# A change to a kernel

A Trainium2 kernel in Tile for eight cores. Each change is traced through the code before it is run; then its result is given, and at the end why.

## The inputs

From the reference program:

~~~python
kernel_name = 'mk_seq_preln_d1_jaxref_r4_a699bd'
~~~

The reference program's inputs, by name, type and shape, before any split over the cores:

~~~text
L0_attn_x: bfloat16 [8, 1024, 256]
L0_attn_w_qkva: bfloat16 [768, 256]
L0_attn_gamma: bfloat16 [256]
L0_ffn_router_w: bfloat16 [256, 8]
L0_ffn_w0_kernel: bfloat16 [8, 256, 1368]
L0_ffn_w1_kernel: bfloat16 [8, 256, 1368]
L0_ffn_wo_kernel: bfloat16 [8, 1368, 256]
~~~

## The kernel

This version passes the check below.

~~~python
from contextlib import ExitStack
import concourse.bass as bass
import concourse.tile as tile
from concourse import mybir
from concourse.libnrt import (
    PhysicalAddress,
    get_dma_mask_from_physical,
    logical_to_physical_core_id,
)
F32 = mybir.dt.float32
F32R = mybir.dt.float32r
F16 = mybir.dt.float16
BF16 = mybir.dt.bfloat16
I32 = mybir.dt.int32
U32 = mybir.dt.uint32
U16 = mybir.dt.uint16
ALU = mybir.AluOpType
ACTF = mybir.ActivationFunctionType
ET = mybir.EngineType
X = mybir.AxisListType.X
T = 1024
D = 256
H = 1368
E = 8
C = 256
KT = T // 128
HC = 11
LN_EPS = 1e-5
W = 138
def input_shard_spec():
    return {"L0_attn_x": (("core_a", "core_b", "hbm"), None, None)}
def chunk_rows(c):
    return 128 if c < 10 else H - 1280
def kernel(tc, ins, outs):
    nc = tc.nc
    x_d = ins["L0_attn_x"]
    wq_d = ins["L0_attn_w_qkva"]
    gm_d = ins["L0_attn_gamma"]
    rw_d = ins["L0_ffn_router_w"]
    w0_d = ins["L0_ffn_w0_kernel"]
    w1_d = ins["L0_ffn_w1_kernel"]
    wo_d = ins["L0_ffn_wo_kernel"]
    out = outs[0]
    with (
        tc.sbuf_pool(name="const", bufs=1) as cp,
        tc.sbuf_pool(name="wts", bufs=5) as wp,
        tc.sbuf_pool(name="big", bufs=1) as bp,
        tc.psum_pool(name="ps", bufs=1) as pp,
        ExitStack() as ctx,
    ):
        xs = bp.tile([128, KT, D], BF16, name="xs")
        xr = x_d[0].rearrange("(k p) d -> p k d", p=128)
        wq = bp.tile([128, 6, D], BF16, name="wq")
        for q in range(4):
            eng = nc.sync if q % 2 == 0 else nc.scalar
            if q == 2:
                eng.dma_start(out=wq[:], in_=wq_d[:, :].rearrange("(c p) d -> p c d", p=128))
            eng.dma_start(out=xs[:, 2 * q : 2 * q + 2, :], in_=xr[:, 2 * q : 2 * q + 2, :])
        rwb = cp.tile([128, 2, E], BF16, name="rwb")
        nc.gpsimd.dma_start(out=rwb[:], in_=rw_d[:, :].rearrange("(p j) e -> p j e", j=2))
        gm = cp.tile([128, 2], F32, name="gm")
        nc.gpsimd.dma_start(out=gm[:], in_=gm_d[:].rearrange("(p j) -> p j", j=2))
        w0s, w1s, wos = [], [], []
        def load_expert(e):
            w0 = wp.tile([128, 2, H], BF16, name="w0")
            w1 = wp.tile([128, 2, H], BF16, name="w1")
            wo = wp.tile([128, HC, D], BF16, name="wo")
            if e == 0:
                nc.gpsimd.tensor_copy(w0[0:1, 0, 0:1], xs[0:1, 7, 0:1])
                nc.gpsimd.tensor_copy(w1[0:1, 0, 0:1], xs[0:1, 7, 0:1])
            nc.sync.dma_start(out=w0[:], in_=w0_d[e].rearrange("(p j) h -> p j h", j=2))
            nc.sync.dma_start(out=w1[:], in_=w1_d[e].rearrange("(p j) h -> p j h", j=2))
            nc.sync.dma_start(out=wo[:, 0:10, :], in_=wo_d[e, 0:1280, :].rearrange("(c p) m -> p c m", p=128))
            nc.sync.dma_start(out=wo[0 : H - 1280, 10, :], in_=wo_d[e, 1280:H, :])
            w0s.append(w0)
            w1s.append(w1)
            wos.append(wo)
        xn = bp.tile([128, T, 2], BF16, name="xn")
        x1td = bp.tile([128, KT, D], F32, name="x1td")
        accd = tc.dram_tile([T + 256, D], F32, name="accd")
        mv = cp.tile([128, KT, 2], F32, name="mv")
        mv2 = cp.tile([128, KT, 2], F32, name="mv2")
        rstd = cp.tile([128, KT], F32, name="rstd")
        lg = cp.tile([128, KT, W - 128], F32, name="lg")
        oh = cp.tile([128, 2, KT, E], BF16, name="oh")
        mx = cp.tile([128, KT, 8], F32, name="mx")
        ix = cp.tile([128, KT, 8], U32, name="ix")
        ec = cp.tile([128, 2, KT], F32, name="ec")
        idx = cp.tile([128, E, 16], U16, name="idx")
        tg = cp.tile([128, 3, 24], F32, name="tg")
        sidx = cp.tile([128, 24], U32, name="sidx")
        region = ExitStack()
        region.enter_context(tc.manual_schedule(engines={ET.PE, ET.Activation, ET.DVE, ET.Pool}))
        with (
            tc.sbuf_pool(name="att", bufs=1) as ap_,
            tc.sbuf_pool(name="att2", bufs=2) as ap2,
        ):
            warm = cp.tile([128, 512], BF16, name="warm")
            nc.vector.memset(warm[:], 0.0)
            one = cp.tile([128, 1], F32, name="one")
            nc.vector.memset(one[:], 1.0)
            dummy = cp.tile([128, 4], F32, name="dummy")
            nc.scalar.activation(dummy[:, 0:1], one[:], ACTF.Sigmoid)
            mhalf = cp.tile([128, KT], F32, name="mhalf")
            nc.vector.memset(mhalf[:], -0.5)
            ones256 = cp.tile([128, 128], BF16, name="ones256")
            nc.vector.memset(ones256[:], 1.0 / D)
            onesb = cp.tile([128, 128], BF16, name="onesb")
            nc.vector.memset(onesb[:], 1.0)
            seven = cp.tile([128, 128], BF16, name="seven")
            nc.vector.memset(seven[:], -7.5 / 128)
            ib = cp.tile([128, 2, W], BF16, name="ib")
            idb = ib[:, 0, 0:128]
            nc.gpsimd.memset(idb, 0.0)
            nc.gpsimd.affine_select(
                out=idb, in_=idb, compare_op=ALU.not_equal, fill=1.0, base=0,
                pattern=[[-1, 128]], channel_multiplier=1,
            )
            iff = cp.tile([128, 2, W], F32R, name="iff")
            nc.vector.tensor_copy(iff[:, 0, 0:128], idb)
            nmw = cp.tile([128, W - 136], F32, name="nmw")
            nc.vector.memset(nmw[:], -1.0 / (16 * D))
            idh = cp.tile([128, 128], F16, name="idh")
            nc.vector.tensor_copy(idh[:], idb)
            trif = cp.tile([128, 128], F32, name="trif")
            nc.gpsimd.memset(trif[:], 1.0)
            nc.gpsimd.affine_select(
                out=trif[:], in_=trif[:], compare_op=ALU.is_gt, fill=0.0, base=0,
                pattern=[[1, 128]], channel_multiplier=-1,
            )
            io8 = cp.tile([128, E], F32, name="io8")
            nc.gpsimd.iota(io8[:], pattern=[[1, E]], base=0, channel_multiplier=0, allow_small_or_imprecise_dtypes=True)
            tok2 = cp.tile([128, 2 * KT], F16, name="tok2")
            nc.gpsimd.iota(tok2[:], pattern=[[0, 2], [128, KT]], base=0, channel_multiplier=1, allow_small_or_imprecise_dtypes=True)
            dum = cp.tile([128, 24], F32, name="dum")
            nc.gpsimd.iota(dum[:], pattern=[[0, 8], [128, 3]], base=T, channel_multiplier=1, allow_small_or_imprecise_dtypes=True)
            def warm_up(n, tag):
                pw_ = pp.tile([128, 512], F32, name="pwarm", tag=tag, bufs=4)
                for i in range(n):
                    nc.tensor.matmul(pw_[:], lhsT=warm[:, 0:128], rhs=warm[:], start=True, stop=True)
            def warm_on(n, pt):
                for i in range(n):
                    nc.tensor.matmul(pt[:], lhsT=warm[:, 0:128], rhs=warm[:], start=True, stop=True)
            warm_up(5, "att")
            h = ap_.tile([128, KT, D], F16, name="h")
            vfl = cp.tile([128, KT], F32, name="vfl")
            r1 = cp.tile([128, KT], F32, name="r1")
            def stats1(k):
                st = cp.tile([128, 6], F32, name=f"st{k}")
                nc.vector.bn_stats(out=st[:], in_=xs[:, k, :])
                return lambda: nc.vector.bn_aggr(out=mv[:, k, :], in_=st[:])
            def scale1(f):
                ks = slice(f * 4, f * 4 + 4)
                nc.vector.tensor_scalar(vfl[:, ks], mv[:, ks, 1], LN_EPS * 1e-24 / D, None, ALU.max)
                nc.gpsimd.tensor_tensor(r1[:, ks], vfl[:, ks], mhalf[:, 0:4], ALU.pow)
            def norm1(f):
                for k in range(f * 4, f * 4 + 4):
                    cut = 128 if k == 7 else D
                    for eng, a, b in ((nc.vector, 0, cut), (nc.gpsimd, cut, D)):
                        if a < b:
                            eng.tensor_scalar(
                                h[:, k, a:b], xs[:, k, a:b], mv[:, k, 0:1], r1[:, k : k + 1], ALU.subtract, ALU.mult
                            )
            hT = ap_.tile([128, 2, T], F16, name="hT")
            def turn(f):
                if f == 0:
                    ph = pp.tile([128, 2, 512], F16, name="ph", tag="tp", bufs=4)
                    ph = [ph[:, 0, :], ph[:, 1, :]]
                    order = [(kk, j) for kk in range(4) for j in range(2)]
                else:
                    ph = [pp.tile([128, 512], F16, name="ph1", tag="tp", bufs=4)[:] for _ in range(2)]
                    order = [(kk, j) for j in range(2) for kk in range(4)]
                for kk, j in order:
                    nc.tensor.transpose(ph[j][:, kk * 128 : (kk + 1) * 128], h[:, f * 4 + kk, j::2], idh[:])
                return ph
            def keep_h(f, j, ph):
                nc.scalar.copy(hT[:, j, f * 512 : (f + 1) * 512], ph[j])
            xT = ap_.tile([128, 2, T], BF16, name="xT")
            pxs = {}
            def turn_x(f):
                px = pp.tile([128, 2, 512], BF16, name="px", tag="tp", bufs=4)
                for kk in range(4):
                    for j in range(2):
                        nc.tensor.transpose(px[:, j, kk * 128 : (kk + 1) * 128], xs[:, f * 4 + kk, j::2], idb)
                pxs[f] = px
            def keep_xT(f):
                nc.scalar.copy(xT[:, :, f * 512 : (f + 1) * 512], pxs[f][:])
            aggs = [stats1(k) for k in range(4)]
            for g in aggs:
                g()
            scale1(0)
            turn_x(0)
            warm_up(2, "att")
            keep_xT(0)
            prw = pp.tile([128, E], F32, name="prw", tag="att", bufs=4)
            for j in range(2):
                nc.tensor.matmul(prw[:], lhsT=ones256[:], rhs=rwb[:, j, :], start=(j == 0), stop=(j == 1))
            aggs = [stats1(k) for k in range(4, 6)]
            wT = ap_.tile([128, 2, 3 * D], F16, name="wT")
            for j in range(2):
                pw = pp.tile([128, 3 * D], BF16, name="pw", tag="tp", bufs=4)
                for c in range(6):
                    nc.tensor.transpose(pw[:, c * 128 : (c + 1) * 128], wq[:, c, j::2], idb)
                nc.scalar.activation(wT[:, j, :], pw[:], ACTF.Copy, scale=gm[:, j : j + 1])
            turn_x(1)
            warm_up(1, "att")
            norm1(0)
            ph = turn(0)
            keep_h(0, 0, ph)
            keep_h(0, 1, ph)
            keep_xT(1)
            aggs += [stats1(k) for k in range(6, 8)]
            for g in aggs:
                g()
            scale1(1)
            rwc = cp.tile([128, 2, E], F32, name="rwc")
            nc.vector.tensor_tensor(rwc[:], rwb[:], prw[:].unsqueeze(1).to_broadcast([128, 2, E]), ALU.subtract)
            rwh = cp.tile([128, 2, E], BF16, name="rwh")
            nc.vector.tensor_copy(rwh[:], rwc[:])
            rwl = cp.tile([128, 2, E], BF16, name="rwl")
            nc.vector.tensor_tensor(rwl[:], rwc[:], rwh[:], ALU.subtract)
            norm1(1)
            load_expert(0)
            for m, src in ((ib, rwh), (iff, rwc)):
                nc.gpsimd.tensor_copy(m[:, 0, 128:136], src[:, 0, :])
                nc.gpsimd.tensor_copy(m[:, 0, 136:W], nmw[:])
                nc.gpsimd.tensor_copy(m[:, 1, 0:8], src[:, 1, :])
                nc.gpsimd.tensor_copy(m[:, 1, 8 : W - 128], nmw[:])
                nc.gpsimd.tensor_copy(m[:, 1, W - 128 : W], m[:, 0, 0:128])
            def proj(f, *ss, tag="att"):
                pss = [pp.tile([128, 512], F32, name="pj", tag=tag, bufs=4) for _ in ss]
                for j in range(2):
                    for ps, (sx, jj) in zip(pss, ss):
                        nc.tensor.matmul(
                            ps[:], lhsT=wT[:, j, sx * D + jj : (sx + 1) * D : 2], rhs=hT[:, j, f * 512 : (f + 1) * 512],
                            start=(j == 0), stop=(j == 1),
                        )
                return pss
            def gate_(pa):
                a = ap2.tile([128, 512], F32, name="a")
                nc.scalar.activation(a[:], pa[:], ACTF.Sigmoid)
                return a
            ys = [[None, None], [None, None]]
            def scan(f, jj, a, pkv):
                y = ap2.tile([128, 512], F32, name=f"y{jj}")
                nc.vector.tensor_tensor_scan(
                    y[:], a[:], pkv[:], 0.0 if f == 0 else ys[0][jj][:, 511:512], ALU.mult, ALU.add
                )
                ys[f][jj] = y
            qys = [ap_.tile([128, 2, 512], F32R, name=f"qy{f}") for f in range(2)]
            def outp(f, jj, pq):
                nc.vector.tensor_tensor(qys[f][:, jj, :], ys[f][jj][:], pq[:], ALU.mult)
            a0, k0, a1, k1 = proj(0, (2, 0), (1, 0), (2, 1), (1, 1))
            a0 = gate_(a0)
            scan(0, 0, a0, k0)
            a1 = gate_(a1)
            scan(0, 1, a1, k1)
            (q0,) = proj(0, (0, 0), tag="tp")
            ph = turn(1)
            keep_h(1, 0, ph)
            keep_h(1, 1, ph)
            (q1,) = proj(0, (0, 1), tag="tp")
            qs = ap_.tile([128, 512], F32, name="qs")
            nc.scalar.copy(qs[:], q0[:])
            nc.gpsimd.tensor_tensor(qys[0][:, 0, :], ys[0][0][:], qs[:], ALU.mult)
            a0, k0 = proj(1, (2, 0), (1, 0))
            a0 = gate_(a0)
            outp(0, 1, q1)
            scan(1, 0, a0, k0)
            a1, k1 = proj(1, (2, 1), (1, 1))
            a1 = gate_(a1)
            scan(1, 1, a1, k1)
            nc.scalar.activation(dummy[:, 1:2], one[:], ACTF.Gelu_apprx_tanh)
            trib = cp.tile([128, 128], BF16, name="trib")
            nc.gpsimd.tensor_copy(trib[:], trif[:])
            io16 = cp.tile([128, 136], F16, name="io16")
            nc.gpsimd.iota(io16[:], pattern=[[16, 136]], base=0, channel_multiplier=0, allow_small_or_imprecise_dtypes=True)
            io128 = cp.tile([128, 24], F16, name="io128")
            nc.gpsimd.iota(io128[:], pattern=[[128, 24]], base=0, channel_multiplier=0, allow_small_or_imprecise_dtypes=True)
            nio = cp.tile([128, 128], F16, name="nio")
            nc.gpsimd.iota(nio[:], pattern=[[-1, 128]], base=0, channel_multiplier=0, allow_small_or_imprecise_dtypes=True)
            nc.gpsimd.tensor_scalar(nio[:], nio[:], 7.5, None, ALU.add)
            zero = cp.tile([128, D], F32, name="zero")
            nc.gpsimd.memset(zero[:], 0.0)
            sio = cp.tile([128, C], F16, name="sio")
            nc.gpsimd.iota(sio[:], pattern=[[1, C]], base=0, channel_multiplier=0, allow_small_or_imprecise_dtypes=True)
            nc.gpsimd.tensor_scalar(sio[:], sio[:], -7.5, None, ALU.add)
            io1k = cp.tile([128, T], F16, name="io1k")
            nc.gpsimd.iota(io1k[:], pattern=[[1, T]], base=0, channel_multiplier=0, allow_small_or_imprecise_dtypes=True)
            for e in range(1, E):
                load_expert(e)
            def x_part(k):
                pt = pp.tile([128, 2 * W], F32, name="pt", tag="tp" if k < 4 else "att", bufs=4)
                ts = slice(k * 128, (k + 1) * 128)
                for j in range(2):
                    nc.tensor.matmul(
                        pt[:, j * 128 : j * 128 + W], lhsT=xT[:, j, ts], rhs=ib[:, j, :], start=(j == 0), stop=False, skip_group_check=True
                    )
                for j in range(2):
                    nc.tensor.matmul(
                        pt[:, 128:136], lhsT=xT[:, j, ts], rhs=rwl[:, j, :], start=False, stop=False, skip_group_check=True
                    )
                return pt
            def y_part(k, j, pt):
                f, kk = divmod(k, 4)
                nc.tensor.matmul(
                    pt[:, j * 128 : j * 128 + W], lhsT=qys[f][:, j, kk * 128 : (kk + 1) * 128], rhs=iff[:, j, :],
                    start=False, stop=(j == 1), skip_group_check=True,
                )
            def keep_x1(k, pt):
                nc.scalar.activation(
                    x1td[:, k, :].rearrange("t (p j) -> t j p", j=2),
                    pt[:].rearrange("t (j b) -> t j b", j=2)[:, :, 0:128], ACTF.Copy,
                )
            def keep_lg(k, pt):
                nc.vector.tensor_copy(lg[:, k, :], pt[:, 128:W])
            def rows(pt):
                return pt[:].rearrange("t (j b) -> t j b", j=2)[:, :, 0:128]
            def spread(k, pt=None):
                junk = cp.tile([128, D], BF16, name="junk", bufs=2)
                nc.scalar.activation(
                    junk[:] if pt is None else junk[:].rearrange("t (j p) -> t j p", j=2),
                    x1td[:, k, :] if pt is None else rows(pt),
                    ACTF.Square, bias=lg[:, k, 8:9], scale=1.0 / 16, accum_out=mv2[:, k, 1:2],
                )
            pc = pp.tile([128, 2, KT, E], F32, name="pc", tag="tp", bufs=4)
            def choose(f):
                ks = slice(f * 4, f * 4 + 4)
                nc.vector.tensor_copy(ec[:, :, ks], ix[:, ks, 0:2].rearrange("p k c -> p c k"))
                one_hots(f)
            def one_hots(f):
                ks = slice(f * 4, f * 4 + 4)
                nc.vector.tensor_tensor(
                    oh[:, :, ks, :],
                    ec[:, :, ks].unsqueeze(3).to_broadcast([128, 2, 4, E]),
                    io8[:].unsqueeze(1).unsqueeze(1).to_broadcast([128, 2, 4, E]),
                    ALU.is_equal,
                )
            def count(f):
                ks = slice(f * 4, f * 4 + 4)
                if f == 0:
                    nc.tensor.matmul(
                        pc[:].rearrange("p c k e -> p (c k e)"), lhsT=seven[:], rhs=onesb[:], start=True, stop=False, skip_group_check=True
                    )
                nc.tensor.matmul(pc[:, :, ks, :], lhsT=trib[:], rhs=oh[:, :, ks, :], start=False, stop=False, skip_group_check=True)
                for dk in range(1, 4):
                    nc.tensor.matmul(
                        pc[:, :, f * 4 + dk : f * 4 + 4, :], lhsT=onesb[:], rhs=oh[:, :, f * 4 : f * 4 + 4 - dk, :],
                        start=False, stop=(f == 1 and dk == 3), skip_group_check=True,
                    )
                if f == 0:
                    for k in range(4):
                        nc.tensor.matmul(
                            pc[:, :, 4:8, :], lhsT=onesb[:],
                            rhs=oh[:, :, k : k + 1, :].to_broadcast([128, 2, 4, E]),
                            start=False, stop=False, skip_group_check=True,
                        )
            var = cp.tile([128, KT], F32, name="var")
            nmean = cp.tile([128, KT], F32, name="nmean")
            nm2 = cp.tile([128, KT], F32, name="nm2")
            xnt = ap_.tile([128, KT, D], BF16, name="xnt")
            def norm2(k, eng, pt=None):
                dst, src = xnt[:, k, :], x1td[:, k, :]
                if pt is not None:
                    dst, src = dst.rearrange("t (p j) -> t j p", j=2), rows(pt)
                if eng is nc.scalar:
                    nc.scalar.activation(
                        dst, src, ACTF.Identity, bias=nm2[:, k : k + 1], scale=rstd[:, k : k + 1]
                    )
                else:
                    eng.tensor_scalar(dst, src, rstd[:, k : k + 1], nm2[:, k : k + 1], ALU.mult, ALU.add)
            pxns = {}
            def turn_xn(f, a, b):
                if a == 0:
                    pxns[f] = pp.tile([128, 2, 512], BF16, name="pxn", tag="tp", bufs=4)
                pxn = pxns[f]
                for kk in range(a, b):
                    for j in range(2):
                        nc.tensor.transpose(pxn[:, j, kk * 128 : (kk + 1) * 128], xnt[:, f * 4 + kk, j::2], idb)
            def keep_xn(f, a, b):
                nc.scalar.copy(
                    xn[:, f * 512 + a : f * 512 + b, :].rearrange("p t j -> p j t"), pxns[f][:, :, a:b]
                )
            def top2(ks):
                for k in ks:
                    nc.vector.max(out=mx[:, k, :], in_=lg[:, k, 0:E])
                for k in ks:
                    nc.vector.max_index(out=ix[:, k, :], in_max=mx[:, k, :], in_values=lg[:, k, 0:E])
            pts = []
            (pq0,) = proj(1, (0, 0))
            pts = [x_part(k) for k in range(4)]
            (pq1,) = proj(1, (0, 1))
            for k in range(4):
                for j in range(2):
                    y_part(k, j, pts[k])
            outp(1, 0, pq0)
            outp(1, 1, pq1)
            for k in range(4):
                keep_x1(k, pts[k])
                keep_lg(k, pts[k])
            for k in (0, 1, 2):
                spread(k)
            sts = {k: cp.tile([128, 6], F32, name=f"st2_{k}") for k in (3,)}
            def stats2(*ks):
                for k in ks:
                    nc.vector.bn_stats(out=sts[k][:], in_=x1td[:, k, :])
                for k in ks:
                    nc.vector.bn_aggr(out=mv2[:, k, :], in_=sts[k][:])
            def scale2(f):
                ks = slice(f * 4, f * 4 + 4)
                if f == 0:
                    nc.gpsimd.tensor_scalar(nmean[:, ks], lg[:, ks, 8], 16.0, None, ALU.mult)
                nc.gpsimd.tensor_scalar(var[:, ks], mv2[:, ks, 1], LN_EPS, None, ALU.add)
                nc.gpsimd.tensor_tensor(rstd[:, ks], var[:, ks], mhalf[:, 0:4], ALU.pow)
                nc.gpsimd.tensor_tensor(nm2[:, ks], nmean[:, ks], rstd[:, ks], ALU.mult)
            for k in (3,):
                nc.vector.bn_stats(out=sts[k][:], in_=x1td[:, k, :])
            pts = [x_part(k) for k in range(4, 8)]
            for k in range(4, 8):
                for j in range(2):
                    y_part(k, j, pts[k - 4])
            fill = {
                4: [lambda: max_(1), lambda: max_(2)],
                5: [lambda: max_(3)],
                6: [lambda: find(0), lambda: find(1), lambda: find(2)],
                7: [lambda: find(3)],
            }
            def aggr2(k):
                nc.vector.bn_aggr(out=mv2[:, k, :], in_=sts[k][:])
            def max_(k):
                nc.vector.max(out=mx[:, k, :], in_=lg[:, k, 0:E])
            def find(k):
                nc.vector.max_index(out=ix[:, k, :], in_max=mx[:, k, :], in_values=lg[:, k, 0:E])
            max_(0)
            aggr2(3)
            for k in range(4, 8):
                keep_lg(k, pts[k - 4])
                spread(k, pts[k - 4])
                for job in fill[k]:
                    job()
            scale2(0)
            nc.gpsimd.tensor_scalar(nmean[:, 4:8], lg[:, 4:8, 8], 16.0, None, ALU.mult)
            nc.vector.tensor_copy(ec[:, :, 0:4], ix[:, 0:4, 0:2].rearrange("p k c -> p c k"))
            for k in range(4, 8):
                nc.vector.max(out=mx[:, k, :], in_=lg[:, k, 0:E])
            one_hots(0)
            for k in range(4, 8):
                nc.vector.max_index(out=ix[:, k, :], in_max=mx[:, k, :], in_values=lg[:, k, 0:E])
            choose(1)
            pn = pp.tile([128, E], F32, name="pn", tag="tp", bufs=4)
            psx = [pp.tile([128, 512], F32, name=f"psx{j}", tag="tp", bufs=4) for j in range(2)]
            warm_on(4, psx[0])
            count(0)
            for k in range(4):
                nc.tensor.matmul(pn[:], lhsT=onesb[:], rhs=oh[:, 0, k, :], start=(k == 0), stop=False)
            for k in range(4, 8):
                nc.tensor.matmul(pn[:], lhsT=onesb[:], rhs=oh[:, 0, k, :], start=False, stop=(k == KT - 1))
            count(1)
            warm_on(3, psx[1])
            scale2(1)
            norm2(2, nc.vector)
            for k in (1, 3, 0):
                norm2(k, nc.scalar)
            keep_x1(6, pts[2])
            cnt = cp.tile([128, E], F32, name="cnt")
            pos = cp.tile([128, 2, KT, E], F32, name="pos")
            v0 = cp.tile([128, 2, KT], F32, name="v0")
            nc.vector.tensor_tensor(v0[:, 0], pc[:, 0, :, 0], oh[:, 0, :, 0], ALU.mult)
            nc.vector.scalar_tensor_tensor(v0[:, 1], pc[:, 1, :, 0], pn[:, 0:1], oh[:, 1, :, 0], ALU.add, ALU.mult)
            nc.vector.tensor_tensor(v0[:, 0], v0[:, 0], v0[:, 1], ALU.add)
            pick = cp.tile([128, KT, C], BF16, name="pick")
            def picks(k):
                nc.vector.tensor_scalar(pick[:, k, :], sio[:], v0[:, 0, k : k + 1], None, ALU.is_equal)
            def sel(k, j):
                nc.tensor.matmul(
                    psx[j][:, 0:C], lhsT=xnt[:, k, j::2], rhs=pick[:, k, :], start=(k == 2), stop=(k == 7)
                )
            norm2(5, nc.scalar, pts[1])
            norm2(7, nc.scalar, pts[3])
            norm2(6, nc.gpsimd)
            seq = (2, 1, 3, 0, 4, 5, 6, 7)
            for k in seq:
                picks(k)
                if k == 4:
                    norm2(k, nc.vector, pts[0])
                sel(k, 0)
                if k not in seq[-3:]:
                    sel(k, 1)
            for k in seq[-3:]:
                sel(k, 1)
            turn_xn(0, 0, 2)
            x0 = cp.tile([128, 2, C], BF16, name="x0")
            for j in range(2):
                nc.scalar.copy(x0[:, j, :], psx[j][:, 0:C])
            for k in (4, 5, 7):
                keep_x1(k, pts[k - 4])
            xd = cp.tile([128, KT, E + 1], F32, name="xd")
            nc.gpsimd.tensor_tensor(xd[:, :, 0:E], lg[:, :, 0:E], mx[:, :, 0:1].to_broadcast([128, KT, E]), ALU.subtract)
            nc.gpsimd.tensor_tensor(xd[:, :, E], mx[:, :, 1], mx[:, :, 0], ALU.subtract)
            nc.gpsimd.tensor_tensor(xd[:], xd[:], rstd[:].unsqueeze(2).to_broadcast([128, KT, E + 1]), ALU.mult)
            th = cp.tile([128, KT, E + 1], F32, name="th")
            ex = cp.tile([128, KT, E + 1], F32, name="ex")
            B16 = 1.5 * 2 ** 27
            B128 = 1.5 * 2 ** 30
            NT = 2 * KT
            pcs = cp.tile([128, NT], F32, name="pcs")
            pcl = cp.tile([128, NT], F32, name="pcl")
            t16 = cp.tile([128, NT], F32, name="t16")
            ec272 = cp.tile([128, NT], F32, name="ec272")
            m16 = cp.tile([128, NT], F16, name="m16")
            l16 = cp.tile([128, NT], F16, name="l16")
            ol = cp.tile([128, NT, 16], F16, name="ol")
            olr = cp.tile([128, NT, 8, 16], F16, name="olr")
            t128 = cp.tile([128, NT], F32, name="t128")
            ec3 = cp.tile([128, NT], F32, name="ec3")
            h128 = cp.tile([128, NT], F16, name="h128")
            l128 = cp.tile([128, NT], F16, name="l128")
            es = cp.tile([128, KT], F32, name="es")
            gate = cp.tile([128, 2, KT], F32, name="gate")
            o24 = cp.tile([128, NT, 3, 24], F16, name="o24")
            oh1 = cp.tile([128, NT, 128], F16, name="oh1")
            gf = gate[:].rearrange("p c k -> p (c k)")
            ecf = ec[:].rearrange("p c k -> p (c k)")
            def cmp_one_hot(out_ap, iota_ap, val, n):
                nc.vector.tensor_tensor(
                    out_ap, iota_ap.unsqueeze(1).to_broadcast([128, NT, n]),
                    val[:].unsqueeze(2).to_broadcast([128, NT, n]), ALU.is_equal,
                )
            def small1():
                nc.vector.tensor_copy(cnt[:], pn[:])
                nc.vector.tensor_tensor(pos[:, 0], pc[:, 0], oh[:, 0], ALU.mult)
                nc.vector.tensor_tensor(
                    pos[:, 1], pc[:, 1], cnt[:].unsqueeze(1).to_broadcast([128, KT, E]), ALU.add
                )
                nc.vector.tensor_scalar(ec272[:], ecf, 272.0, None, ALU.mult)
                nc.vector.tensor_tensor(pos[:, 1], pos[:, 1], oh[:, 1], ALU.mult)
                nc.vector.tensor_scalar(ec3[:], ecf, 384.0, None, ALU.mult)
                nc.vector.tensor_reduce(
                    out=pcs[:], in_=pos[:].rearrange("p c k e -> p (c k) e"), axis=X, op=ALU.add
                )
                nc.vector.tensor_scalar(t16[:], pcs[:], float(C) - 7.5, B16, ALU.min, ALU.add)
                nc.vector.tensor_scalar(pcl[:], pcs[:], float(C) - 7.5, None, ALU.min)
                nc.vector.tensor_scalar(t128[:], pcl[:], -56.0, B128, ALU.add, ALU.add)
                nc.vector.scalar_tensor_tensor(l16[:], t16[:], -B16, pcl[:], ALU.add, ALU.subtract)
                nc.vector.scalar_tensor_tensor(m16[:], t16[:], -B16, ec272[:], ALU.add, ALU.add)
            def table1():
                cmp_one_hot(ol[:], nio[:, 0:16], l16, 16)
            oms = {}
            def table2(e, n, at=0, room=None):
                if at == 0:
                    oms[e] = cp.tile([128, NT, 17 * (room or n)], F16, name=f"om{e}")
                a, b = 17 * at, 17 * (at + n)
                cmp_one_hot(oms[e][:, :, a:b], io16[:, 17 * e + a : 17 * e + b], m16, 17 * n)
            def table3():
                nc.vector.tensor_tensor(
                    ol[:], ol[:], tok2[:].unsqueeze(2).to_broadcast([128, NT, 16]), ALU.mult
                )
            def table4():
                nc.vector.tensor_copy(olr[:], ol[:].unsqueeze(2).to_broadcast([128, NT, 8, 16]))
            def table5(e, n):
                pidx = pp.tile([128, 17 * n], F32, name="pidx", tag="tp", bufs=4)
                for i in range(NT):
                    nc.tensor.matmul(
                        pidx[:], lhsT=olr[:, i].rearrange("p a b -> p (a b)"), rhs=oms[e][:, i, :], start=(i == 0), stop=(i == NT - 1)
                    )
                nc.vector.tensor_scalar(
                    idx[:, e : e + n, :], pidx[:].rearrange("p (e c) -> p e c", c=17)[:, :, 0:16], 2.0, None, ALU.mult
                )
            def small2():
                nc.vector.tensor_scalar(ex[:], th[:], -1.0, 1.0, ALU.mult, ALU.add)
                nc.vector.reciprocal(ex[:], ex[:])
                nc.vector.scalar_tensor_tensor(ex[:], th[:], 1.0, ex[:], ALU.add, ALU.mult)
                nc.vector.tensor_reduce(out=es[:], in_=ex[:, :, 0:E], axis=X, op=ALU.add)
                nc.vector.scalar_tensor_tensor(h128[:], t128[:], -B128, ec3[:], ALU.add, ALU.add)
                nc.vector.scalar_tensor_tensor(l128[:], t128[:], -B128, pcl[:], ALU.add, ALU.subtract)
                nc.vector.reciprocal(gate[:, 0, :], es[:])
                nc.vector.tensor_tensor(gate[:, 1, :], ex[:, :, E], gate[:, 0, :], ALU.mult)
            def token_rows(i):
                sl = slice(2 * i, 2 * i + 2)
                nc.vector.tensor_tensor(
                    oh1[:, sl, :], nio[:].unsqueeze(1).to_broadcast([128, 2, 128]),
                    l128[:, sl].unsqueeze(2).to_broadcast([128, 2, 128]), ALU.is_equal,
                )
            def slot_cols(half, c):
                sl = slice(8 * half, 8 * half + 8)
                if c == 2:
                    nc.vector.tensor_tensor(
                        o24[:, sl, 2, :], io128[:].unsqueeze(1).to_broadcast([128, 8, 24]),
                        h128[:, sl].unsqueeze(2).to_broadcast([128, 8, 24]), ALU.is_equal,
                    )
                else:
                    val = (tok2[:], gf)[c]
                    nc.vector.tensor_tensor(
                        o24[:, sl, c, :], o24[:, sl, 2, :], val[:, sl].unsqueeze(2).to_broadcast([128, 8, 24]), ALU.mult
                    )
            def slot_table():
                ptg = pp.tile([128, 3, 24], F32, name="ptg", tag="tp", bufs=4)
                for i in range(NT):
                    nc.tensor.matmul(ptg[:], lhsT=oh1[:, i], rhs=o24[:, i], start=(i == 0), stop=(i == NT - 1))
                nc.vector.tensor_copy(tg[:], ptg[:])
                tmp = cp.tile([128, 24], F32, name="tmp")
                nc.vector.scalar_tensor_tensor(tmp[:], tg[:, 2], -1.0, dum[:], ALU.add, ALU.mult)
                nc.vector.tensor_tensor(sidx[:], tg[:, 0], tmp[:], ALU.subtract)
            small1()
            table1()
        bp2 = ctx.enter_context(tc.sbuf_pool(name="big2", bufs=1))
        every = bp2.tile([128, KT, 8, D], BF16, name="every")
        mine = bp2.tile([128, KT, D], BF16, name="mine")
        with tc.sbuf_pool(name="moe", bufs=2) as mp:
            NS = E - 1
            xgs = {0: [x0[:, j, :] for j in range(2)]}
            def gather(e, used):
                xg = mp.tile([128, 512, 2], BF16, name="xg", bufs=2)
                nc.gpsimd.indirect_copy(xg[:], xn[:], idx[:, e : e + 2, :].rearrange("p e c -> p (e c)"), True)
                for ee in used:
                    xgs[ee] = [xg[:, (ee - e) * C : (ee - e + 1) * C, j] for j in range(2)]
            hids, eos_, combs, eot = {}, {}, {}, {}
            last = []
            def w01(e, c):
                n = chunk_rows(c)
                if c == 0:
                    hids[e] = mp.tile([128, HC, C], BF16, name="hid")
                ab = pp.tile([128, 2, C], F32, name="ab", tag="att", bufs=4)
                order = [(j, w) for j in range(2) for w in range(2)] if e == 0 else [(j, w) for w in range(2) for j in range(2)]
                for i, (j, w) in enumerate(order):
                    nc.tensor.matmul(
                        ab[0:n, w, :], lhsT=(w0s, w1s)[w][e][:, j, c * 128 : c * 128 + n], rhs=xgs[e][j],
                        start=(i == 0), stop=(j == 1), skip_group_check=True,
                    )
                    if (e, c, i) == (0, 0, 1):
                        turn_xn(0, 2, 3)
                g = mp.tile([128, C], BF16, name="g", bufs=3)
                nc.scalar.activation(g[0:n], ab[0:n, 0, :], ACTF.Gelu_apprx_tanh)
                nc.vector.tensor_tensor(hids[e][0:n, c, :], g[0:n], ab[0:n, 1, :], ALU.mult)
            def scatter(e):
                new = []
                for hf in range(2):
                    col = 3 * e + hf
                    sc = nc.gpsimd.indirect_dma_start(
                        out=accd[:, :], out_offset=bass.IndirectOffsetOnAxis(ap=sidx[:, col : col + 1], axis=0),
                        in_=eos_[e][hf], in_offset=None, compute_op=ALU.add,
                    )
                    new.append(sc)
                tc.declare_no_dep(
                    new[1].ins, new[0].ins, reason="slots of one expert are distinct tokens, empty ones distinct spare rows"
                )
                after(new[0], last)
                last[:] = new
            def after(ins, earlier):
                for p in earlier:
                    tc.add_manual_dep(
                        ins.ins, p.ins.name, mybir.DependencyInfo(mybir.DependencyClass.Sync, mybir.DependencyReason.DATA),
                        reason="sums in memory",
                    )
            def wo_(e, c, hfs=(0, 1)):
                n = chunk_rows(c)
                if c == 0:
                    eot[e] = [pp.tile([128, D], F32, name="eo", tag="tp", bufs=4) for _ in range(2)]
                    if e < NS:
                        et = mp.tile([128, 2, D], F32, name="eos", bufs=2)
                        eos_[e] = [et[:, 0, :], et[:, 1, :]]
                    else:
                        eos_[e] = [mp.tile([128, D], BF16, name=f"eosb{hf}", bufs=1)[:] for hf in range(2)]
                for hf in hfs:
                    nc.tensor.matmul(
                        eot[e][hf][:], lhsT=hids[e][0:n, c, hf * 128 : (hf + 1) * 128], rhs=wos[e][0:n, c, :],
                        start=(c == 0), stop=(c == HC - 1),
                    )
                if c == HC - 1:
                    for hf in hfs:
                        col = 3 * e + hf
                        if e == 0:
                            nc.scalar.copy(eos_[e][hf], eot[e][hf][:])
                        elif e == E - 1 and hf == 1:
                            nc.vector.tensor_scalar(eos_[e][hf], eot[e][hf][:], tg[:, 1, col : col + 1], None, ALU.mult)
                        else:
                            nc.scalar.activation(eos_[e][hf], eot[e][hf][:], ACTF.Copy, scale=tg[:, 1, col : col + 1])
                    if 0 < e < NS:
                        scatter(e)
            def first_scatter():
                for hf in range(2):
                    nc.gpsimd.tensor_scalar(eos_[0][hf], eos_[0][hf], tg[:, 1, hf : hf + 1], None, ALU.mult)
                scatter(0)
            def make_comb(e, u):
                if u == 0:
                    combs[e] = mp.tile([128, 2, T], BF16, name="comb", bufs=1)
                nc.vector.tensor_scalar(
                    combs[e][:, u, :], io1k[:], tg[:, 0, 3 * e + u : 3 * e + u + 1], None, ALU.is_equal
                )
            def cmb(e, hf, k):
                nc.tensor.matmul(
                    acc[k][:], lhsT=combs[e][:, hf, k * 128 : (k + 1) * 128], rhs=eos_[e][hf],
                    start=(hf == 0), stop=(hf == 1),
                )
            def xn_rest():
                keep_xn(1, 256, 512)
                nc.scalar.dma_start(out=accd[0:T, :].rearrange("(k p) d -> p k d", p=128), in_=x1td[:])
                nc.scalar.dma_start(
                    out=accd[T : T + 256, :].rearrange("(u p) d -> p u d", u=2), in_=zero[:].unsqueeze(1).to_broadcast([128, 2, D])
                )
            jobs = {
                0: [lambda: table2(1, 2), lambda: turn_xn(0, 3, 4)],
                1: [table3, lambda: keep_xn(0, 0, 256), lambda: turn_xn(1, 0, 4)],
                2: [table4, lambda: keep_xn(0, 256, 512)],
                3: [lambda: keep_xn(1, 0, 256)],
                4: [xn_rest],
                5: [lambda: table5(1, 2), lambda: gather(1, (1, 2)), lambda: nc.scalar.activation(th[:], xd[:], ACTF.Tanh, scale=0.5)],
                6: [small2],
                10: [lambda: table2(3, 2, 0, 5)],
                12: [lambda: table2(3, 3, 2)],
                22: [lambda: table5(3, 5), lambda: gather(3, (3, 4))],
                23: [slot_table, first_scatter],
            }
            for i in range(8):
                jobs.setdefault(8 + i, []).append(lambda i=i: token_rows(i))
            for i, (c, f) in enumerate((c, f) for c in (2, 0, 1) for f in range(2)):
                jobs[16 + i] = [lambda f=f, c=c: slot_cols(f, c)]
            jobs[3 * HC + 4] = [lambda: gather(5, (5,))]
            jobs[5 * HC + 4] = [lambda: gather(6, (6, 7))]
            jobs[6 * HC + 4] = [lambda: make_comb(E - 1, 0)]
            jobs[6 * HC + 7] = [lambda: make_comb(E - 1, 1)]
            nwo = 0
            for g in range(E * HC + 5):
                e, c = divmod(g, HC)
                if e < E:
                    w01(e, c)
                while nwo < E * HC and nwo <= g - (4 if e == 0 else 5 if g >= E * HC - 3 else 3):
                    if nwo < E * HC - 2:
                        wo_(*divmod(nwo, HC))
                    elif nwo == E * HC - 1:
                        for hf in range(2):
                            for c_ in (HC - 2, HC - 1):
                                wo_(E - 1, c_, (hf,))
                    nwo += 1
                for job in jobs.get(g, ()):
                    job()
            acc = [pp.tile([128, D], F32, name=f"acc{k}", tag="att" if k < 4 else "tp", bufs=4) for k in range(KT)]
            for k0 in range(0, KT, 2):
                for hf in range(2):
                    for k in range(k0, k0 + 2):
                        cmb(E - 1, hf, k)
            back = bp2.tile([128, 4, 2 * D], F32, name="back")
            for i in range(4):
                ld = nc.sync.dma_start(
                    out=back[:, i, :].rearrange("p (u d) -> p u d", u=2),
                    in_=accd[i * 256 : i * 256 + 256, :].rearrange("(u p) d -> p u d", p=128),
                )
                after(ld, last)
            for i in range(4):
                for u in range(2):
                    nc.vector.tensor_tensor(
                        mine[:, 2 * i + u, :], acc[2 * i + u][:], back[:, i, u * D : (u + 1) * D], ALU.add
                    )
        region.close()
        pieces = [(0, 0, 64), (0, 64, 128)] + [(k, 0, 128) for k in range(1, KT)]
        with tc.collective(replica_groups=[list(range(8))], shared_outs=[every[:]], sems=len(pieces)) as cc:
            for arm in tc.SwitchCoreId([ET.Pool, ET.SP, ET.Activation], n=256):
                rank = arm.logical % 8
                base = arm.logical - rank
                phys = lambda r: logical_to_physical_core_id(base + r, arm.node_id_4, trn_type="TRN2")
                if rank == 0:
                    def own(eng, a, b):
                        eng.dma_start(
                            out=out[0, a * 128 : b * 128, :].rearrange("(u p) d -> p u d", p=128), in_=mine[:, a:b, :]
                        )
                    own(nc.sync, 0, 2)
                    own(nc.scalar, 2, 4)
                    inc = sum(bin(get_dma_mask_from_physical(phys(r), phys(0))).count("1") for r in range(1, 8))
                    cc.wait_entry_barrier(synchronizes=[every[:]])
                    for i, (k, a, b) in enumerate(pieces):
                        cc.wait_inc(cc.sems[i], inc, acquire=[every[a:b, k]])
                        eng = nc.sync if i % 2 == 0 else nc.scalar
                        eng.dma_start(
                            out=out[1:8, k * 128 + a : k * 128 + b, :].rearrange("r p d -> p r d"),
                            in_=every[a:b, k, 1:8, :],
                        )
                        if i == 1:
                            own(nc.scalar, 4, 6)
                        if k == 1:
                            own(nc.scalar, 6, 8)
                else:
                    pa = PhysicalAddress.from_phys(phys(0), node_id=arm.node_id_4)
                    for i, (k, a, b) in enumerate(pieces):
                        cc.remote_dma(
                            every[a:b, k, rank, :], mine[a:b, k, :], remote_sem=cc.sems[i], pid=pa.pnc, routing_id=pa.rid,
                            dma_engine_mask=get_dma_mask_from_physical(phys(rank), phys(0)),
                        )
~~~

## The check

Each version is built for the chip and then run in the instruction-level simulator with its race detector on. The run must end, and the outputs must be finite and agree with the reference within bounds. A version can fail by a data race, a semaphore race, a deadlock, NaN or inf, wrong values, a read of memory that it has not written, or a refusal by the build. The simulator fills memory that was never written with NaN and refuses most reads of bytes that still belong to an earlier tile. Tile gives a tile its slot at its first write; tiles of one tag take their slots in the order in which the code first writes them, while other ready work may be reordered; a deadlock over slots is found when the kernel is built. The race detector takes semaphore waits and drains, with what follows from them, as order. Queue order serves between TensorE's matmuls and transposes, except in the row-tile case below; on another engine it does not order a compute instruction's write after an earlier compute instruction's read, whatever the distance. It also counts as data races, when nothing orders them, two engines on one PSUM bank and 32-partition quadrant, reads included; two matmuls from different row tiles of one tiling mode into one bank and quadrant; and two Pool instructions in which different Q7 cores both read or both write the same 16 partitions, the cores being counted from each operand's start partition. A wait on an engine's compute instruction covers its earlier compute instructions. Most reads of SBUF or PSUM bytes last written under another tensor's name are refused, padding included.

## Change 1, to the kernel above

~~~diff
--- before.py
+++ after.py
@@ -706,15 +706,15 @@
                 4: [xn_rest],
                 5: [lambda: table5(1, 2), lambda: gather(1, (1, 2)), lambda: nc.scalar.activation(th[:], xd[:], ACTF.Tanh, scale=0.5)],
                 6: [small2],
-                10: [lambda: table2(3, 2, 0, 5)],
-                12: [lambda: table2(3, 3, 2)],
-                22: [lambda: table5(3, 5), lambda: gather(3, (3, 4))],
+                21: [lambda: table2(3, 2, 0, 5)],
+                24: [lambda: table2(3, 3, 2)],
+                26: [lambda: table5(3, 5), lambda: gather(3, (3, 4))],
                 23: [slot_table, first_scatter],
             }
             for i in range(8):
                 jobs.setdefault(8 + i, []).append(lambda i=i: token_rows(i))
             for i, (c, f) in enumerate((c, f) for c in (2, 0, 1) for f in range(2)):
-                jobs[16 + i] = [lambda f=f, c=c: slot_cols(f, c)]
+                jobs[15 + i] = [lambda f=f, c=c: slot_cols(f, c)]
             jobs[3 * HC + 4] = [lambda: gather(5, (5,))]
             jobs[5 * HC + 4] = [lambda: gather(6, (6, 7))]
             jobs[6 * HC + 4] = [lambda: make_comb(E - 1, 0)]
~~~

### Trace

1. Hunk, in order.
 - `table2(3, 2, 0, 5)` moves from key 10 to key 21. It writes the first 34 columns of each row of `oms[3]`, on DVE.
 - `table2(3, 3, 2)` moves from key 12 to key 24. It writes columns 34 to 85 of `oms[3]`.
 - `table5(3, 5), gather(3, (3, 4))` moves from key 22 to key 26. This touches `pidx` (PSUM tag "tp"), `idx[:, 3:8]` and an `xg` slot.
 - The six `slot_cols` jobs move from keys 16..21 to 15..20. They write `o24`.
 - `slot_table` and `first_scatter` stay at key 23.

2. Are the `om3` halves complete before `table5(3, 5)`? `table2` creates `oms[3]` with 17*5 = 85 columns when `at == 0`, at g=21. The second call writes 17*2 = 34 to 17*5 = 85 at g=24. The read at g=26 covers all 85. Sources `m16` and `io16` come earlier, and `io16` has 136 columns while the slice reaches 51+85 = 136. The tables are complete.

3. Does the gather still precede its users? Expert 3 starts at g=33 (3*11), where `w01` reads `xgs[3]`; the dictionary entry is made at g=26. `idx` is filled for experts 3..7 by `table5` in the same key, before `gather(3)`. `gather(5)` comes at g=37 and `gather(6)` at g=59, both later. `xg` has two slots: gather 1 takes one and gather 3 the other; gather 5 needs the first, last used by expert 2 at g=32. The order is possible.

4. Can the "tp" slots jam, with four buffers? Expert 1's two `eo` tiles are created when nwo=11, at g=14. Their last matmuls are at nwo=21, g=24, followed by evacuation. `ptg` is taken at g=23 and released by the copy to `tg`. Expert 2's two `eo` tiles come at nwo=22, g=25, and `pidx` follows at g=26. At g=25 the live tiles are at most expert 2's pair, with `ptg` and expert 1's pair already read by earlier-coded instructions. At g=26 `pidx` follows two live tiles. No cycle appears.

5. Does first_scatter on Pool, now ahead of gather 3, lose something? It writes `eos_[0]` and reads `tg`, which `slot_table` fills in the same key. `scatter(1)` follows at g=24, after g=23. The chain through `last` is unchanged.

6. Which jobs sit at each key after both loops? The first loop is `jobs.setdefault(8 + i, []).append(lambda i=i: token_rows(i))` for i = 0..7, filling keys 8, 9, ..., 15. In the changed dictionary keys 8..15 start empty, so each list holds one `token_rows`. Key 15 holds `token_rows(7)`.

7. The second loop then runs `jobs[15 + i] = [lambda f=f, c=c: slot_cols(f, c)]`. This is an assignment, not an append.
 - i=0: key 15 becomes `[slot_cols(0, 2)]`, and `token_rows(7)` is dropped.
 - i=1: key 16 is `slot_cols(1, 2)`.
 - i=3: key 18 is `slot_cols(1, 0)`.
 - i=5: key 20 is `slot_cols(1, 1)`.
 The old loop began at 16 and overwrote nothing. Key 21 from the literal survives, as do 23, 24 and 26.

8. What did the dropped call write? `token_rows(i)` has `sl = slice(2 * i, 2 * i + 2)`, so i=7 writes `oh1[:, 14:16, :]`. The remaining calls cover 0 to 13. Is there another writer of `oh1`? The tile is created in `cp`, and the only write in the printed code is inside `token_rows`. Bytes of rows 14 and 15, 2*128*2 = 512 per partition, stay unwritten.

9. Are they read? `slot_table` runs `for i in range(NT)` with NT = 16 and `lhsT=oh1[:, i]`, so i=14 and i=15 load the unwritten rows as stationary operand at g=23. The `oh1` tile has its own name in a pool with one buffer, so these bytes are NaN fill or some earlier holder's; either way no valid one-hot stands there. Whatever would follow in `ptg`, `tg`, `sidx` and the gates is secondary to the read.

10. Other `slot_cols` order: c=2 at 15 and 16 precedes c=0 at 17, 18 and c=1 at 19, 20. `h128` comes from `small2` at g=6, and `gate` too. `o24` is complete for all 16 entries.

11. Weighing: the moved table, gather and PSUM work closes. The lost `token_rows(7)` is certain on every schedule, and its first effect is the matmul in `slot_table` reading `oh1[:, 14]`. The forecast is a failure through a read of memory never written.

Verdict before the run: it reads memory that it has not written, or goes out of bounds (chance of passing: 2 in 100).

### Result

The version read memory that it had not written, or went out of bounds.

~~~text
concourse.bass_interp.WorkerFailure: Worker process crashed during simulation: 1 (exit code 1), 2 (exit code 1), 3 (exit code 1), 4 (exit code 1), 5 (exit code 1), 6 (exit code 1), 7 (exit code 1), 8 (exit code 1)
Worker 1 raised RuntimeError: Attempt to read data for sbuf tensor oh1_663 (id: 132) accessed memory that's uninitialized
(The other workers' errors are in this exception's `raised`, and on stderr.)
~~~

## Trying a fix

Steps 7 to 9 found this fault: the assignment at `jobs[15 + i]` drops `token_rows(7)` at key 15, so `oh1[:, 14:16, :]` stays unwritten, matching the uninitialized tensor `oh1_663`. The repair must keep both jobs; appending does so and leaves every moved key in place.

~~~diff
--- before.py
+++ after.py
@@ -715,5 +715,5 @@
                 jobs.setdefault(8 + i, []).append(lambda i=i: token_rows(i))
             for i, (c, f) in enumerate((c, f) for c in (2, 0, 1) for f in range(2)):
-                jobs[15 + i] = [lambda f=f, c=c: slot_cols(f, c)]
+                jobs.setdefault(15 + i, []).append(lambda f=f, c=c: slot_cols(f, c))
             jobs[3 * HC + 4] = [lambda: gather(5, (5,))]
             jobs[5 * HC + 4] = [lambda: gather(6, (6, 7))]
~~~

Key 15 now runs `token_rows(7)` and then `slot_cols(0, 2)`, so all 16 entries of `oh1` are written before `slot_table` at key 23. Keys 16 to 20 hold one job each, and no tile is added. The remaining risk is a hidden fault in the moved table work, but `om3` is complete at key 24, `pidx` finds a free "tp" slot at key 26, and `gather(3, (3, 4))` precedes expert 3 at 33. A pass is expected. Chance of passing: 95 in 100.

The patched version passed the check.

The run confirms that appending at key 15 keeps `token_rows(7)` and that no second failure was hidden behind it; the patched version was not run on a chip. The patch cures the fault and gives up no part of the change; key 15 now carries two DVE jobs. Placing the `token_rows` loop after the `slot_cols` loop would also keep both, since `setdefault` then appends to the assigned list. Key 15 itself is not required: `token_rows(7)` needs only to come after `small2` at key 6, which writes `l128`, and before `slot_table` at key 23.

## Why change 1 failed

The deciding rule, that memory never written may as a rule not be read, comes from the check and the message; the overwriting comes from the code. Before the change the assignments took keys 16 to 21, just past the last `token_rows` key, and no literal entry stood on them.

A chip would be harmed too. The one-hot rows for second choices of k=6 and 7 are absent, and leftover bytes enter `ptg`, then token numbers, gates and `sidx`. Which values result was not measured.

The trace in hindsight. The deciding step is 7, which ran the second loop by hand and saw the assignment drop a job; steps 8 and 9 carried that to the read. The patched version keeps `table2` at 21 and 24, `table5` and `gather(3, (3, 4))` at 26, and `slot_cols` at 15 to 20, and it passes. That settles in the simulator the doubts of steps 2 to 5 and 10 about the tables, the gather order, the "tp" slots and the earlier `first_scatter`.

To carry over. When jobs move between keys of a schedule dictionary, list the keys each loop fills and check whether a plain assignment lands on a key that already holds a job, from the literal or from an earlier loop; then look among the jobs that vanish for the only writer of bytes that a later job reads, even where other jobs write the rest of the tile.
